# A change to a kernel

A Trainium2 kernel in raw Bass. Each change is traced through the code before it is run; then its result is given, and at the end why.

## The inputs

From the reference program:

~~~python
kernel_name = 'mk_gnn_preln_d2_gnn_r8_e1ab3c'
~~~

The reference program's inputs, by name, type and shape:

~~~text
x: float32 [12500, 32]
src: int32 [200000]
dst: int32 [200000]
edge_attr_16: float32 [200000, 16]
L0_gnn_Wf1: float32 [80, 64]
L0_gnn_bf1: float32 [64]
L0_gnn_Wf2: float32 [64, 64]
L0_gnn_bf2: float32 [64]
L0_gnn_Wn1: float32 [64, 64]
L0_gnn_bn1: float32 [64]
L0_gnn_Wn2: float32 [64, 32]
L0_gnn_bn2: float32 [32]
~~~

## The kernel

This version passes the check below. Parts that the changes do not touch are left out, as marked.

~~~python
from contextlib import ExitStack
import concourse.bass as bass
from concourse import mybir
P = 128
F32 = mybir.dt.float32
BF16 = mybir.dt.bfloat16
I32 = mybir.dt.int32
U32 = mybir.dt.uint32
ALU = mybir.AluOpType
ACT = mybir.ActivationFunctionType
AX = mybir.AxisListType.X
N, D, E, EA, HID = 12500, 32, 200000, 16, 64
NB = -(-N // P)
U = 4
R = 4
NBP = -(-(NB + 1) // (2 * U)) * 2 * U
NG = NBP // U
W = U * R
NI = -(-(-(-E // P) + NB) // W)
J = NI * W
EP = (-(-E // P) + W) * P
NP, NC = 125, E // 125
# ... lines 23 to 26 left out
JC = J // 4
DA, DB, HC = 13, 8, 800
EA_PARTS = 8
H3 = 3 * D
SW = 4
TW = -(-(-(-E // P)) // W)
# ... lines 33 to 39 stand in the diff
        self.eng, self.sem, self.n, self.base, self.tick = eng, sem, 0, 0, tick
    def link(self, ins):
        self.n += 1
        ins.then_inc(self.sem, 1)
        return self.n
    def wait(self, mark=None):
        self.eng.wait_ge(self.sem, self.base + (self.n if mark is None else mark))
        if self.tick is not None:
            self.eng.sem_inc(self.tick, 1)
    def step(self, ins):
        self.link(ins)
        self.wait()
def bcast(ap, n):
# ... lines 53 to 59 stand in the diff
        def sem(name):
            return ctx.enter_context(nc.semaphore(name))
        def sems(name, n):
            return [sem(f"{name}{i}") for i in range(n)]
        def dram(name, shape, dt=F32):
            return nc.dram_tensor(name, shape, dt).ap()
        by_d_sd = dram("by_d_sd", [EP, 2], I32)
# ... lines 67 to 73 stand in the diff
        iota_h = sb("iota_h", [P, P], BF16)
        iota_blk1 = sb("iota_blk1", [P, NB])
        ones = sb("ones", [P, P])
        ident = sb("ident", [P, P])
        before = sb("before", [P, P])
# ... lines 79 to 81 left out
        ident_h = sb("ident_h", [P, P], BF16)
        thr_row = sb("thr_row", [P, NB + 1])
# ... lines 84 to 89 left out
        hsum = sb("hsum", [DA * 8, DB])
# ... lines 91 to 98 stand in the diff
        wn1 = sb("wn1", [HID, HID])
        bn1c = sb("bn1c", [2 * HID, 1])
        wn2 = sb("wn2", [2 * HID, 2, D])
        bn2r = sb("bn2r", [1, D])
        xs = sb("xs", [P, NBP, D])
# ... lines 104 to 114 stand in the diff
        srec = [rest[:, w * W * REC:(w + 1) * W * REC].rearrange("p (t c) -> p t c", c=REC) for w in range(SW)]
        at_ = SW * W * REC
        accs = rest[:, at_:at_ + 2 * U * ACC].rearrange("p (k u c) -> p k u c", k=2, u=U)
# ... lines 118 to 127 left out
        wide = sb("wide", [P, 2, J])
        wide_flat = wide[:, :, :].rearrange("p k j -> p (k j)")
        A_, B_ = DA * HC // 2, DB * HC // 2
# ... lines 131 to 137 stand in the diff
        blk_i = tmp_flat[0:NP, 0:NC].bitcast(I32)
        digits = tmp_flat[0:NP, NC:2 * NC].bitcast(BF16).rearrange("p (k c) -> p k c", k=2)
        nblk = tmp_flat[0:NP, NC:NC + NC // 2].bitcast(BF16)
        later = tmp_flat[0:NP, NC + NC // 2:2 * NC].bitcast(BF16)
# ... lines 142 to 145 left out
        lt = sb("lt", [NP, NB + 1])
        first_i = sb("first_i", [NP, 1], I32)
        first_f = sb("first_f", [NP, 1])
# ... lines 149 to 169 left out
        blk = [sched[32 * k:32 * k + 1, :] for k in (2, 3)]
# ... lines 171 to 177 left out
        ohd_h = sb("ohd_h", [P, 2, U, P], BF16)
# ... lines 179 to 182 left out
        oht = sb("oht", [P, 2, U, P])
# ... lines 184 to 192 stand in the diff
        s_oh = [ohd[:, 0, :, :], ohd[:, 1, :, :], oht[:, 0, :, :], oht[:, 1, :, :]]
        src_row = sb("src_row", [P, SW, W])
        didx = sb("didx", [P, SW, W, 2], I32)
        h2g = ring_flat[:, LN_:LN_ + RING * W * D].rearrange("p (t f) -> p t f", f=D)
# ... lines 197 to 213 left out
        pb = [ctx.enter_context(nc.psum_tensor(f"bank{i}", [P, 512], F32)) for i in range(8)]
        x_in, w_in, nat_in = sem("x_in"), sem("w_in"), sem("nat_in")
        by_d_copied, ea_first, tail_written = sem("by_d_copied"), sem("ea_first"), sem("tail_written")
        tails_set = sem("tails_set")
        consts = sem("consts")
# ... lines 219 to 226 stand in the diff
        ld_nat, gs_ready = sems("ld_nat", 8), sem("gs_ready")
        hd_ps, cmb_ready, ohd32_ready = sem("hd_ps"), sem("cmb_ready"), sem("ohd32_ready")
        b1_ready = sem("b1_ready")
        hot_ready, hist_ps, hexp_ready, ncol_ps, ncol_ready = sem("hot_ready"), sem("hist_ps"), sem("hexp_ready"), sem("ncol_ps"), sem("ncol_ready")
        first_in, lt_ready, row_ps, row_ready, rows_in = sem("first_in"), sem("lt_ready"), sem("row_ps"), sem("row_ready"), sem("rows_in")
        start_ready = sem("start_ready")
        n_ready, tiles_ready, tend_ready = sem("n_ready"), sem("tiles_ready"), sem("tend_ready")
        ge_ready, sched_ps, sched_read, sched_done = sem("ge_ready"), sem("sched_ps"), sem("sched_read"), sem("sched_done")
        viol_ready, viol_in, flag_ready = sem("viol_ready"), sem("viol_in"), sem("flag_ready")
        fb_ld, fb_sc = sem("fb_ld"), sems("fb_sc", EA // 2 + 1)
        ld_sd, ld_ea, gat, sct = sems("ld_sd", R), sems("ld_ea", R), sems("gat", R), sems("sct", R)
# ... lines 238 to 240 left out
        pool_tick, act_tick, pe_tick, dve_tick = sem("pool_tick"), sem("act_tick"), sem("pe_tick"), sem("dve_tick")
# ... lines 242 to 253 left out
        gathered = sem("gathered")
# ... lines 255 to 274 left out
        def rounds_of(eng, n, body):
            body(0, True, False)
            with eng.Fori(1, n - 1) as i:
                body(i, False, False)
            body(n - 1, False, True)
        def span(eng, a, b, body):
            if b - a == 1:
                body(a, False, False)
            else:
                with eng.Fori(a, b) as i:
                    body(i, False, False)
        def ea_part(c):
            n = EP // EA_PARTS
            return tuple(t[:, c * n:(c + 1) * n].rearrange("f (a e) -> f a e", e=n // 16) for t in (by_d_ea, ea))
        @block.sync
# ... lines 290 to 313 stand in the diff
                        sp.wait_ge(relu_ready, i * R + r + 1 - R)
                    for u in range(U):
# ... lines 316 to 324 stand in the diff
            sp.dma_start(records[E:EP - W * P, :], tail_rec[0:EP - W * P - E, :]).then_inc(tail_written, 16)
            sp.dma_start(records[EP - W * P:EP, :].rearrange("(t p) f -> p t f", p=P), bcast_mid(tail_rec[:, :], W)).then_inc(tail_written, 16)
            with sp.Fori(1, NTW // 8) as s:
# ... lines 328 to 334 stand in the diff
            sp.wait_ge(tail_written, 32)
            def load_records(i, first, last):
                for w in range(SW):
                    at = nc.values_load_multi_w_load_instructions(
                        window[0:1, bass.ds(i * SW + w, 1)], engines=[sp.engine], min_val=0, max_val=EP - W * P,
                        skip_runtime_bounds_check_because="the schedule clamps it to this range")[1][0]
                    if not first:
                        sp.wait_ge(ssum_ready, (i * SW + w + 1) * R - SW * R)
                    sp.dma_start(srec[w], records[bass.ds(at, W * P), :].rearrange("(t p) c -> p t c", p=P)).then_inc(ld_srec[w], 16)
            rounds_of(sp, NI // SW, load_records)
            sp.wait_ge(h2_ready, 1)
            sp.dma_start(h2_rows.rearrange("(b p) f -> p b f", p=P), h[:, :, :]).then_inc(h2_written, 16)
            def load_dst(i, first, windows=SW):
                for w in range(windows):
                    if not first:
                        sp.wait_ge(gh[w], 16 * W * i)
# ... lines 351 to 356 left out
            sp.wait_ge(all_added, 1)
            sp.dma_start(out[0:N_FULL * P, :].rearrange("(b p) f -> p b f", p=P), xs[:, 0:N_FULL, :]).then_inc(y_out, 16)
# ... lines 359 to 366 stand in the diff
            ea_cols = ea[:, 0:E].rearrange("f (p c) -> p f c", p=NP)
            last_at = pool.to_reg(EA * EP - 1)
# ... lines 369 to 376 left out
            own.wait()
# ... lines 378 to 451 left out
        def _(pool):
# ... lines 453 to 476 left out
            pool.wait_ge(by_d_copied, 16)
            pool.wait_ge(flag_ready, 1)
            unsorted_edges = pool.value_load(flag[0:1, 0:1], min_val=0, max_val=1 << 20)
            with pool.If(unsorted_edges > 0):
                pool.wait_ge(ea_first, 16)
# ... lines 482 to 487 left out
            with nc.allow_non_contiguous_dma(reason="one index of each row"):
                pool.dma_start(first_i[:, :], by_d_sd[0:E, :].rearrange("(p c) k -> p c k", p=NP)[:, 0, 1:2]).then_inc(first_in, 16)
            pool.wait_ge(row_ready, 1)
# ... lines 491 to 511 stand in the diff
                pool.sem_inc(pool_tick, 1)
                pool.wait_ge(relu_ready, i * R + r + 1)
                pool.sem_inc(pool_tick, 1)
                for u in range(U):
                    nc.gpsimd.indirect_dma_start(
                        out=records, out_offset=bass.IndirectOffsetOnAxis(ap=pos[:, r, u:u + 1].bitcast(U32), axis=0),
                        in_=rec[:, r, u, :], in_offset=None, bounds_check=end, oob_is_err=False).then_inc(sct[r], 16)
# ... lines 519 to 533 stand in the diff
            def src_one_hots(i, first, last):
                for w in range(SW):
                    pool.wait_ge(src_rows_ready, i * SW + w + 1)
                    pool.sem_inc(pool_tick, 1)
                    nc.gpsimd.tensor_copy(src_row[:, w, :], pairs[:, bass.ds((i * SW + w) * W, W), 0]).then_inc(src_row_copied, 1)
# ... lines 539 to 575 left out
        def _(act):
            def copy_attributes(c):
                to, of = ea_part(c)
                act.dma_start(to, of).then_inc(ea_first if c == 0 else ea_copied, 16)
            act.dma_start(xs[:, 0:NB, :], x.rearrange("p (b f) -> p b f", f=D)).then_inc(x_in, 16)
            act.dma_start(by_d_sd.rearrange("(p c) f -> p (c f)", p=EP // P), sd.rearrange("(p c) f -> p (c f)", p=EP // P)).then_inc(by_d_copied, 16)
# ... lines 582 to 586 left out
            nc.scalar.activation(wf2T[:, :], pb[6][0:HID, 0:ACC], ACT.Copy).then_inc(wf2T_ready, 1)
# ... lines 588 to 593 left out
                copy_attributes(c)
# ... lines 595 to 639 stand in the diff
            def hidden(i, r, first):
                v = i * R + r + 1
                act.wait_ge(pre_ready, v)
                pre = pb[2][:, :].rearrange("p (u c) -> p u c", u=U)
                if not (first and r == 0):
                    act.wait_ge(sum_ready, v - 1)
                nc.scalar.activation(rf[:, :, 0:HID], pre[:, :, 0:HID], ACT.Relu)
                if not first:
                    act.wait_ge(sct[r], 16 * U * i)
                    act.sem_inc(act_tick, 1)
                nc.scalar.copy(rec[:, r, :, HID + 1:REC].bitcast(I32), rec_i[:, r, :, :])
                nc.scalar.activation(rec[:, r, :, 0:HID], pre[:, :, HID:P], ACT.Relu).then_inc(relu_ready, 1)
            def edges(i, first, last):
                for r in range(R):
                    hidden(i, r, first)
                    if r < R - 1:
                        transposed(i, r + 1)
                        expanded(i, r + 1)
                    elif not last:
                        transposed(i + 1, 0)
                        expanded(i + 1, 0)
# ... lines 661 to 663 left out
            def record_indices(i, first, last):
                for w in range(SW):
                    act.wait_ge(ld_srec[w], 16 * (i + 1))
                    act.sem_inc(act_tick, 1)
                    for r in range(R):
                        j0 = (i * SW + w) * W + r * U
                        at = four(act, e0[0], j0, W - 1)
# ... lines 671 to 683 left out
            nc.scalar.activation(stat[:, 1, :], stat[:, 1, :], ACT.Sqrt).then_inc(std2_ready, 1)
        @block.tensor
        def _(pe):
            def histogram(m):
                pe.wait_ge(hot_ready, m + 1)
# ... lines 689 to 694 left out
            nc.tensor.transpose(pb[6][0:HID, 0:ACC], wf2e[:, :], ident[0:ACC, 0:ACC]).then_inc(wf2T_ps, 1)
# ... lines 696 to 716 stand in the diff
                nc.tensor.matmul(pb[7][0:NB, 482:483], upto[0:NB, 0:NB], tile_col[:, 3:4], start=True, stop=True).then_inc(tend_ready, 1)
            def schedule(k, c):
                n = 1 - k
                w = n * (J // JC) + c
                if c == 0:
# ... lines 722 to 767 stand in the diff
                pe.wait_ge(ohd_ready, v)
                pe.sem_inc(pe_tick, 1)
                for u in range(U):
                    ins = nc.tensor.transpose(oht_ps[:, u * P:(u + 1) * P], ohd_h[:, r % 2, u, :], ident_h[:, :])
                ins.then_inc(tp_ready, 1)
            def expand(i, r, very_first=False):
                v = i * R + r + 1
                at = four(pe, blk[1], i * W + r * U, NB)
                if not very_first:
                    pe.wait_ge(cmb_ready, v - 1)
                    pe.sem_inc(pe_tick, 1)
                pe.wait_ge(oht_ready, v)
                pe.sem_inc(pe_tick, 1)
                for u in range(U):
# ... lines 782 to 801 stand in the diff
                o = ohs[:, r % 2, :, :]
                if not (first and r == 0):
                    pe.wait_ge(q_read, v - 1)
                    pe.sem_inc(pe_tick, 1)
# ... lines 806 to 812 left out
            def sums(i, r, first):
                v = i * R + r + 1
                if not (first and r == 0):
                    pe.wait_ge(acc_done, v - 1)
                    pe.sem_inc(pe_tick, 1)
                pe.wait_ge(relu_ready, v)
                pe.sem_inc(pe_tick, 1)
                pe.wait_ge(ohd32_ready, v)
# ... lines 821 to 849 stand in the diff
                    for r in range(R):
                        v = (i * SW + w) * R + r + 1
                        pe.wait_ge(soh_ready, v)
                        pe.sem_inc(pe_tick, 1)
                        pe.wait_ge(phot_ready, v)
                        pe.sem_inc(pe_tick, 1)
# ... lines 856 to 859 left out
            pe.wait_ge(relu_ready, NI * R)
            pe.wait_ge(acc_done, NI * R)
            rounds_of(pe, NI // SW, sum_records)
            nc.tensor.matmul(pb[7][:, 0:D], ones[0:1, :], bn2r[:, :], start=True, stop=True).then_inc(b1_ready, 1)
# ... lines 864 to 901 left out
            def sum_neighbours(i, first, last):
                for w in range(SW):
                    at = window_of(pe, ring_slot, (i * SW + w) * W, RING * W - 1)
# ... lines 905 to 917 left out
        def _(dve):
# ... lines 919 to 930 left out
            def scale_relu(std_sem):
                dve.wait_ge(std_sem, 1)
                own.step(nc.vector.reciprocal(stat[:, 0, :], stat[:, 1, :]))
                own.step(nc.vector.tensor_tensor(h[:, :, :], h[:, :, :], bcast(stat[:, 0, :], D), ALU.mult))
                return nc.vector.tensor_scalar(h[:, :, :], h[:, :, :], 0.0, None, ALU.max)
# ... lines 936 to 954 left out
            mean_of(own, xs, slice(0, NBP))
            dve.wait_ge(viol_in, 16)
            own.step(nc.vector.reduce_sum(flag_f[:, :], viol_row[:, :], axis=AX))
# ... lines 958 to 971 stand in the diff
            def digit_one_hots(m):
                cols = slice(m * HC, (m + 1) * HC)
                for a in range(DA):
                    nc.vector.tensor_scalar(hot_a[m][:, :, a, :], digits[:, 0, cols].rearrange("p (g k) -> p g k", k=8), float(a), None, ALU.is_equal)
# ... lines 976 to 986 stand in the diff
            nc.vector.scalar_tensor_tensor(start_col[:, :], row_f[:, :], float(NC), in_row[:, :], op0=ALU.mult, op1=ALU.add).then_inc(start_ready, 1)
            dve.wait_ge(start_ready, 1)
            for n, k in enumerate((1, 0)):
# ... lines 990 to 993 left out
                else:
# ... lines 995 to 997 left out
                    nc.vector.tensor_tensor(hexp[:, :, :], pick[:, :, :], bcast_mid(hsum[:, :], DA), ALU.mult).then_inc(hexp_ready, 1)
# ... lines 999 to 1005 left out
                own.wait()
# ... lines 1007 to 1010 left out
                nc.vector.tensor_tensor(tile_col[:, 3:4], tile_col[:, 3:4], edge_col[:, 3:4], ALU.mult).then_inc(tiles_ready, 1)
# ... lines 1012 to 1017 left out
                nc.vector.tensor_scalar(ge[:, :], jrow[:, :], tend[:, k:k + 1], None, ALU.is_ge).then_inc(ge_ready, 1)
# ... lines 1019 to 1028 stand in the diff
                    own.step(nc.vector.tensor_scalar(e0[k][:, :], e0f[:, :], top, None, ALU.min))
                    nc.vector.tensor_scalar(gs_row, e0[k][:, :], 7, RG - 1, ALU.arith_shift_right, ALU.bitwise_and).then_inc(gs_ready, 1)
                    dve.sem_inc(sched_done, 1)
                else:
# ... lines 1033 to 1035 left out
                    own.link(nc.vector.tensor_copy(window[:, :], first_))
                    own.step(nc.vector.tensor_tensor(steps[:, :, 1:W], steps[:, :, 1:W], bcast(first_, W - 1), ALU.subtract))
# ... lines 1038 to 1045 stand in the diff
                return [small[:, r % 2, m, :] for m in range(7)]
            def dst_row(i, r):
# ... lines 1048 to 1051 left out
                chain.wait(floats)
                row = chain.link(nc.vector.tensor_tensor(dloc, sdf[:, r % 2, :, 1], base_row[1][:, bass.ds(i * W + r * U, U)], ALU.subtract))
                return row
            def dst_one_hot(r, row):
                dloc, clamp, valid, key, off, skey, _ = small_of(r)
                chain.wait(row)
# ... lines 1058 to 1071 left out
            def add_step(dst, at, src, width, u):
                to = dst[:, bass.ds(at[u], 1), :].rearrange("p a c -> p (a c)")
# ... lines 1074 to 1088 left out
            def add_and_prepare(i, r, first, ahead):
                v = i * R + r + 1
                at = four(dve, blk[1], i * W + r * U, NB)
# ... lines 1092 to 1104 left out
                chain.wait(added)
                add_step(acc, at, pb[3], ACC, 3).then_inc(acc_done, 1)
            assert U == 4
            per = R * (8 + 3 + 3)
            def edges(i, first, last):
                chain.n, chain.base = FRONT, i * per
                for r in range(R):
                    positions(i, r, first)
                    ahead = (i, r + 2) if r < R - 2 else None if last else (i + 1, r + 2 - R)
                    add_and_prepare(i, r, first, ahead)
                assert last or chain.n == FRONT + per, (chain.n, FRONT, per)
            for r in range(2):
# ... lines 1117 to 1123 stand in the diff
            dve.wait_ge(pre_ready, NI * R)
# ... lines 1125 to 1135 left out
            def records_summed(i, first, last):
                schain.n = 0
                added = None
                for w in range(SW):
                    at = window_of(dve, blk[0], (i * SW + w) * W, NB)
# ... lines 1141 to 1183 left out
            def nodes(i, first, last):
# ... lines 1185 to 1191 left out
                for k in range(2):
                    to = xs[:, bass.ds((i * 2 + k) * U, U), :]
# ... lines 1194 to 1200 left out
            def neighbour_one_hot(i, w, r, u):
                col = bass.ds((i * SW + w) * W + r * U + u, 1)
                ins = nc.vector.tensor_tensor(s_oh[r][:, u, :], iota128[:, :], pairs[:, col, 0].broadcast_to([P, P]), ALU.is_equal)
                if u == U - 1:
                    ins.then_inc(noh_ready, 1)
            def neighbours(i, first, last):
                gchain.n = 0
                added = None
                for w in range(SW):
                    at = window_of(dve, blk[0], (i * SW + w) * W, NB)
# ... lines 1211 to 1236 left out
            rounds_of(dve, NI // SW, neighbours)
            dve.sem_inc(all_added, 1)
N_W = 7
# ... lines 1240 to 1245 stand in the diff
    from concourse.bass_utils import run_bass_kernel_spmd
    nc = bacc.Bacc("TRN2", target_bir_lowering=False, num_devices=1)
    w = {name: np.asarray(inputs[f"L0_gnn_{name}"]) for name in ("Wf1", "bf1", "Wf2", "bf2", "Wn1", "bn1", "Wn2", "bn2")}
# ... lines 1249 to 1258 stand in the diff
        wn2[k * HID:(k + 1) * HID, k, :] = w["Wn2"]
    sd = np.zeros((EP, 2), inputs["src"].dtype)
    sd[0:E, 0], sd[0:E, 1], sd[E:EP, 1] = inputs["src"], inputs["dst"], FAR
    ea = np.zeros((EA, EP), np.float32)
# ... lines 1263 to 1269 stand in the diff
    for name, a in laid.items():
        a = np.ascontiguousarray(a)
# ... lines 1272 to 1277 left out
~~~

## The check

Each version is built for the chip and then run in the instruction-level simulator with its race detector on. The run must end, and the outputs must be finite and agree with the reference within bounds. A version can fail by a data race, a semaphore race, a deadlock, NaN or inf, wrong values, a read of memory that it has not written, or a refusal by the build. The simulator fills memory that was never written with NaN and refuses most reads of bytes that still belong to an earlier tile. The race detector takes semaphore waits and drains, with what follows from them, as order. Queue order serves between TensorE's matmuls and transposes, except in the row-tile case below; on another engine it does not order a compute instruction's write after an earlier compute instruction's read, whatever the distance. It also counts as data races, when nothing orders them, two engines on one PSUM bank and 32-partition quadrant, reads included; two matmuls from different row tiles of one tiling mode into one bank and quadrant; and two Pool instructions in which different Q7 cores both read or both write the same 16 partitions, the cores being counted from each operand's start partition. A wait on an engine's compute instruction covers its earlier compute instructions. Most reads of SBUF or PSUM bytes last written under another tensor's name are refused, padding included.

## Change 1, to the kernel above

~~~diff
--- before.py
+++ after.py
@@ -33,7 +33,7 @@
 RING = 16
 RG = 8 * W
 NTW = TW
-assert NI % 8 == 0 and NTW % 8 == 2 and RG >= NB - 1 + 3 * U
+assert NI % 8 == 0 and NTW % 8 == 2
 assert E % 125 == 0 and JC <= 512 and J % 4 == 0 and NI % SW == 0 and TW < NI - SW and EP >= TW * W * P and EP // P - W < TW * W
 class Chain:
     def __init__(self, eng, sem, tick=None):
@@ -53,7 +53,7 @@
     return ap.unsqueeze(2).broadcast_to([ap.shape[0], ap.shape[1], n])
 def bcast_mid(ap, n):
     return ap.unsqueeze(1).broadcast_to([ap.shape[0], n, ap.shape[1]])
-def build(nc, x, sd, ea, w12_in, w3_in, wf2e_in, wn1_in, bn1_in, wn2_in, bn2_in, out):
+def build(nc, x, sd, ea, wdst_in, wsrc_in, wf2e_in, wn1_in, bn1_in, wn2_in, bn2_in, out):
     with ExitStack() as ctx:
         def sb(name, shape, dt=F32):
             return ctx.enter_context(nc.sbuf_tensor(name, shape, dt))
@@ -67,7 +67,7 @@
         by_d_ea = dram("by_d_ea", [EA, EP])
         fb_rows = dram("fb_rows", [NP, NB])
         fb_cols = dram("fb_cols", [NP, NB])
-        t2_rows = dram("t2_rows", [NBP * P, P])
+        h3_rows = dram("h3_rows", [NBP * P, H3], BF16)
         records = dram("records", [EP, REC])
         h2_rows = dram("h2_rows", [NBP * P, D])
         iota128 = sb("iota128", [P, P])
@@ -91,8 +91,8 @@
         hexp = sb("hexp", [DA * 8, DA, DB])
         ncol = sb("ncol", [NB, 1])
         tail_rec = sb("tail_rec", [P, REC])
-        w12 = sb("w12", [P, U, P])
-        w3 = sb("w3", [H3 + 1 + EA, P])
+        wdst = sb("wdst", [H3, P])
+        wsrc = sb("wsrc", [H3 + 1 + EA, P])
         wf2e = sb("wf2e", [ACC, HID])
         wf2T = sb("wf2T", [HID, ACC])
         wflow = sb("wflow", [ACC, 2, 2 * HID])
@@ -104,11 +104,13 @@
         stat = sb("stat", [P, 2, NBP])
         h3 = sb("h3", [P, NBP, H3], BF16)
         ring_flat = sb("ring", [P, RG * P])[:, :]
-        ring = ring_flat.rearrange("p (t c) -> p t c", c=P)
+        hring = ring_flat[:, 0:RG * H3 // 2].bitcast(BF16).rearrange("p (t c) -> p t c", c=H3)
         LN_ = NBP * D
         h = ring_flat[:, 0:LN_].rearrange("p (b f) -> p b f", f=D)
         lnt = ring_flat[:, LN_:2 * LN_].rearrange("p (b f) -> p b f", f=D)
         rest = ring_flat[:, 2 * LN_:RG * P]
+        cmb_dst = rest[0:H3, 0:2 * U * P].rearrange("p (k u n) -> p k u n", k=2, u=U)
+        assert RG * H3 // 2 <= 2 * LN_
         acc = sb("acc", [P, NBP, ACC])
         acc_flat = acc[:, :, :].rearrange("p b c -> p (b c)")
         jrow = sb("jrow", [NB, J])[:, :]
@@ -131,7 +133,6 @@
         hot_a = [t[0:NP, :].bitcast(BF16).rearrange("p (g a k) -> p g a k", a=DA, k=8)
                  for t in (ring_flat[:, LN_:LN_ + A_], ring_flat[:, LN_ + A_:LN_ + 2 * A_])]
         hot_b = [t[0:NP, :].bitcast(BF16).rearrange("p (b c) -> p b c", b=DB) for t in (acc_flat[:, 0:B_], wide_flat[:, 0:B_])]
-        ln_tmp = acc_flat[:, B_:B_ + LN_].rearrange("p (b f) -> p b f", f=D)
         assert LN_ + 2 * A_ <= RG * P and B_ + LN_ <= NBP * ACC and B_ <= 2 * J and NC == 2 * HC and HC % 8 == 0
         base_row = [wide[:, k, :] for k in range(2)]
         tmp_flat = acc_flat[:, B_:B_ + LN_]
@@ -184,9 +185,6 @@
         oht_h = oht[:, 0, :, :].rearrange("p u n -> p (u n)").bitcast(BF16).rearrange("p (k u n) -> p k u n", k=2, u=U)
         cmb_all = sb("cmb", [P, R, U, P])
         cmb = cmb_all[0:H3 + 1 + EA, :, :, :]
-        t2s = cmb_all[:, 0:2, :, :]
-        before_b = ohd_h[:, :, :, :].rearrange("p k u n -> p (k u n)").bitcast(F32)
-        hs, hT = (before_b[:, m * 2 * P:(m + 1) * 2 * P].rearrange("p (k n) -> p k n", k=2) for m in range(2))
         rf = sb("rf", [P, U, ACC])
         junk_d = ohd[:, :, :, :].rearrange("p k u n -> p (k u n)")[:, 0:NC // 2].bitcast(BF16)
         ge = oht[:, :, :, :].rearrange("p k u n -> p (k u n)")[0:NB, 0:J // 2].bitcast(BF16)
@@ -219,8 +217,7 @@
         pool_own, dve_own = sem("pool_own"), sem("dve_own")
         rearranged = sem("rearranged")
         var_ready, std_ready, h_ready = sem("var_ready"), sem("std_ready"), sem("h_ready")
-        hs_ready, hsT_ready, hT_ready, tab_ready = sem("hs_ready"), sem("hsT_ready"), sem("hT_ready"), sem("tab_ready")
-        t2s_ready, t2_written = sem("t2s_ready"), sems("t2_written", 2)
+        h3_written, base_copied, srcT_ps = sem("h3_written"), sem("base_copied"), sem("srcT_ps")
         r1_ready, r2_ready, hi_ready, mid_ready, lo_ready = sem("r1_ready"), sem("r2_ready"), sem("hi_ready"), sem("mid_ready"), sem("lo_ready")
         ea_copied = sem("ea_copied")
         ones_set = sem("ones_set")
@@ -290,24 +287,14 @@
         def _(sp):
             sp.dma_start(nat[:, :, :], sd[0:E, :].rearrange("(p c) k -> p c k", p=NP)).then_inc(nat_in, 16)
             sp.dma_start(row_next[0:NP - 1, :], sd[0:E, :].rearrange("(p c) k -> p c k", p=NP)[1:NP, 0, :]).then_inc(nat_in, 16)
-            for to, of in ((w12[:, :, :].rearrange("p u c -> p (u c)"), w12_in), (w3[:, :], w3_in), (wf2e[:, :], wf2e_in), (wn1[:, :], wn1_in),
+            for to, of in ((wdst[:, :], wdst_in), (wsrc[:, :], wsrc_in), (wf2e[:, :], wf2e_in), (wn1[:, :], wn1_in),
                            (bn1c[:, :], bn1_in), (wn2[:, :, :].rearrange("p k f -> p (k f)"), wn2_in), (bn2r[:, :], bn2_in)):
                 sp.dma_start(to, of).then_inc(w_in, 16)
-            def store_t2(i, first, last):
-                for k in range(2):
-                    sp.wait_ge(t2s_ready, i * 2 + k + 1)
-                    sp.dma_start(t2_rows[bass.ds((i * 2 + k) * (U * P), U * P), :].rearrange("(u p) f -> p u f", p=P),
-                                 t2s[:, k, :, :]).then_inc(t2_written[k], 16)
-            rounds_of(sp, NG // 2, store_t2)
-            sp.wait_ge(sched_done, 1)
-            sp.wait_ge(rearranged, 1)
-            sp.wait_ge(by_d_copied, 16)
-            sp.wait_ge(ea_first, 16)
             def load_sources(i, m):
                 sp.dma_start(sidx[:, m, :, :], by_d_sd[bass.ds(i * (W * P), W * P), :].rearrange("(t p) k -> p t k", p=P)).then_inc(ld_nat[m], 16)
             def load_edges(i, m, first, sources):
                 if sources:
-                    load_sources(i + 1, (m + 1) % 8)
+                    load_sources(i + 2, (m + 2) % 8)
                 for r in range(R):
                     at = four(sp, e0[1], i * W + r * U, EP - W * P)
                     if not first:
@@ -316,9 +303,16 @@
                         sp.dma_start(rec_i[:, r, u, :], by_d_sd[bass.ds(at[u], P), :]).then_inc(ld_sd[r], 16)
                     for u in range(U):
                         sp.dma_start(cmb[H3 + 1:H3 + 1 + EA, r, u, :], by_d_ea[:, bass.ds(at[u], P)]).then_inc(ld_ea[r], 16)
+            sp.wait_ge(rearranged, 1)
+            sp.wait_ge(by_d_copied, 16)
             load_sources(0, 0)
-            for k in range(2):
-                sp.wait_ge(t2_written[k], 16 * (NG // 2))
+            load_sources(1, 1)
+            sp.wait_ge(hi_ready, 1)
+            sp.wait_ge(mid_ready, 1)
+            sp.wait_ge(lo_ready, 1)
+            sp.dma_start(h3_rows.rearrange("(b p) f -> p b f", p=P), h3[:, :, :]).then_inc(h3_written, 16)
+            sp.wait_ge(sched_done, 1)
+            sp.wait_ge(ea_first, 16)
             for m in range(8):
                 load_edges(m, m, m == 0, True)
             sp.wait_ge(ea_copied, 16 * (EA_PARTS - 1))
@@ -328,7 +322,7 @@
                 for m in range(8):
                     load_edges(s * 8 + m, m, False, True)
             for m in range(8):
-                load_edges(NTW // 8 * 8 + m, m, False, m < NTW % 8 - 1)
+                load_edges(NTW // 8 * 8 + m, m, False, m < NTW % 8 - 2)
             sp.wait_ge(sched_done, 2)
             for r in range(R):
                 sp.wait_ge(sct[r], 16 * U * NI)
@@ -359,8 +353,7 @@
             sp.dma_start(out[N_FULL * P:N, :], xs[0:N_TAIL, N_FULL, :]).then_inc(y_out, 16)
             sp.wait_ge(y_out, 32)
             sp.wait_ge(h2_written, 16)
-            for k in range(2):
-                sp.wait_ge(t2_written[k], 16 * (NG // 2))
+            sp.wait_ge(h3_written, 16)
         FB_STEPS = 15
         def rearrange_edges(pool):
             sd_cols = sd[0:E, :].rearrange("(p c) k -> p c k", p=NP)
@@ -491,21 +484,19 @@
             nc.gpsimd.indirect_dma_start(
                 out=rows, out_offset=None, in_=by_d_sd[0:E, :].rearrange("(p c) k -> p (c k)", p=NP),
                 in_offset=bass.IndirectOffsetOnAxis(ap=row_i[:, :].bitcast(U32), axis=0)).then_inc(rows_in, 16)
-            for k in range(2):
-                pool.wait_ge(t2_written[k], 16 * (NG // 2))
             pool.wait_ge(rearranged, 1)
             nc.gpsimd.memset(cmb[H3:H3 + 1, :, :, :], 1.0).then_inc(ones_set, 1)
-            pool.wait_ge(mid_ready, 1)
             pool.wait_ge(hist_ps, 2)
-            pool.wait_ge(sched_done, 2)
+            pool.wait_ge(h3_written, 16)
             end = pool.to_reg(E - 1)
-            def gather_t2(s, m, r):
+            assert RG >= NB - 1 + U * LEAD
+            def gather_h3(s, m, r):
                 if r == 0:
                     pool.wait_ge(ld_nat[m], 16 * (s + 1))
                     pool.sem_inc(pool_tick, 1)
                 for u in range(U):
                     nc.gpsimd.indirect_dma_start(
-                        out=ring[:, m * W + r * U + u, :], out_offset=None, in_=t2_rows,
+                        out=hring[:, m * W + r * U + u, :], out_offset=None, in_=h3_rows,
                         in_offset=bass.IndirectOffsetOnAxis(ap=sidx[:, m, r * U + u, 0:1].bitcast(U32), axis=0)).then_inc(gat[r], 16)
             def scatter_records(i, r):
                 pool.wait_ge(pos_ready, i * R + r + 1)
@@ -519,15 +510,15 @@
             def edges(s, gathers):
                 for m in range(8):
                     for r in range(R):
-                        m2, r2 = m + (r + 2) // R, (r + 2) % R
+                        m2, r2 = m + (r + LEAD) // R, (r + LEAD) % R
+                        scatter_records(s * 8 + m, r)
                         if m2 < gathers:
-                            gather_t2(s + m2 // 8, m2 % 8, r2)
-                        scatter_records(s * 8 + m, r)
-            gather_t2(0, 0, 0)
-            gather_t2(0, 0, 1)
-            edges(0, 9)
+                            gather_h3(s + m2 // 8, m2 % 8, r2)
+            for g in range(LEAD):
+                gather_h3(0, g // R, g % R)
+            edges(0, 10)
             with pool.Fori(1, NTW // 8) as s:
-                edges(s, 9)
+                edges(s, 10)
             edges(NTW // 8, NTW % 8)
             pool.wait_ge(pre_ready, NI * R)
             pool.wait_ge(sum_ready, NI * R)
@@ -595,45 +586,27 @@
             act.wait_ge(var_ready, 1)
             nc.scalar.activation(stat[:, 1, :], stat[:, 1, :], ACT.Sqrt).then_inc(std_ready, 1)
             act.wait_ge(h_ready, 1)
-            def stage_h(i, k, first):
-                if not first:
-                    act.wait_ge(hsT_ready, i * 2 + k - 1)
-                    act.sem_inc(act_tick, 1)
-                nc.scalar.activation(hs[:, k, :].rearrange("p (u f) -> p u f", u=U), h[:, bass.ds((i * 2 + k) * U, U), :], ACT.Copy).then_inc(hs_ready, 1)
-            def tables(i, first, last):
-                for k in range(2):
-                    act.wait_ge(hsT_ready, i * 2 + k + 1)
-                    nc.scalar.activation(hT[:, k, :], pb[k][:, 0:P], ACT.Copy).then_inc(hT_ready, 1)
-                if not last:
-                    for k in range(2):
-                        stage_h(i + 1, k, False)
-                for k in range(2):
-                    act.wait_ge(tab_ready, i * 2 + k + 1)
-                    act.sem_inc(act_tick, 1)
-                    if not first:
-                        act.wait_ge(t2_written[k], 16 * i)
-                        act.sem_inc(act_tick, 1)
-                    nc.scalar.activation(t2s[:, k, :, :].rearrange("p u c -> p (u c)"), pb[2 + k][:, :], ACT.Copy).then_inc(t2s_ready, 1)
-            for k in range(2):
-                stage_h(0, k, True)
-            tables(0, True, False)
             nc.scalar.activation(h3[:, :, 0:D], h, ACT.Copy).then_inc(hi_ready, 1)
-            span(act, 1, 8, tables)
             act.wait_ge(r1_ready, 1)
-            nc.scalar.activation(h3[:, :, D:2 * D], ln_tmp, ACT.Copy).then_inc(mid_ready, 1)
-            span(act, 8, NG // 2 - 1, tables)
-            tables(NG // 2 - 1, False, True)
+            nc.scalar.activation(h3[:, :, D:2 * D], h, ACT.Copy).then_inc(mid_ready, 1)
             act.wait_ge(r2_ready, 1)
-            nc.scalar.activation(h3[:, :, 2 * D:H3], ln_tmp, ACT.Copy).then_inc(lo_ready, 1)
+            nc.scalar.activation(h3[:, :, 2 * D:H3], h, ACT.Copy).then_inc(lo_ready, 1)
+            for n, k in enumerate((1, 0)):
+                for c in range(J // JC):
+                    act.wait_ge(sched_ps, n * (J // JC) + c + 1)
+                    nc.scalar.activation(base_row[k][:, c * JC:(c + 1) * JC], pb[6][:, 0:JC], ACT.Copy).then_inc(base_copied, 1)
             def transposed(i, r):
                 v = i * R + r + 1
                 act.wait_ge(tp_ready, v)
                 nc.scalar.activation(oht_h[:, r % 2, :, :].rearrange("p u n -> p (u n)"), oht_ps, ACT.Copy).then_inc(oht_ready, 1)
             def expanded(i, r):
                 v = i * R + r + 1
+                act.wait_ge(srcT_ps, v)
+                act.sem_inc(act_tick, 1)
+                nc.scalar.activation(cmb[0:H3, r, :, :].rearrange("p u n -> p (u n)"), pb[5][0:H3, :], ACT.Copy)
                 act.wait_ge(hd_ps, v)
                 act.sem_inc(act_tick, 1)
-                nc.scalar.activation(cmb[0:H3, r, :, :].rearrange("p u n -> p (u n)"), pb[1][0:H3, :], ACT.Copy).then_inc(cmb_ready, 1)
+                nc.scalar.activation(cmb_dst[:, r % 2, :, :].rearrange("p u n -> p (u n)"), pb[1][0:H3, :], ACT.Copy).then_inc(cmb_ready, 1)
                 act.wait_ge(ohd_ready, v)
                 act.sem_inc(act_tick, 1)
                 nc.scalar.activation(ohd[:, r % 2, :, :], ohd_h[:, r % 2, :, :], ACT.Copy).then_inc(ohd32_ready, 1)
@@ -696,21 +669,6 @@
             pe.wait_ge(wf2T_ready, 1)
             nc.tensor.matmul(pb[6][0:ACC, 0:HID], wf2T[:, :], wn1[:, :], start=True, stop=True).then_inc(wflow_ps, 1)
             pe.wait_ge(wflow_ready, 1)
-            def transpose_h(i, k):
-                pe.wait_ge(hs_ready, i * 2 + k + 1)
-                nc.tensor.transpose(pb[k][:, 0:P], hs[:, k, :], ident[:, :]).then_inc(hsT_ready, 1)
-            def tables(i, first, last):
-                for k in range(2):
-                    if not first:
-                        pe.wait_ge(t2s_ready, i * 2 + k - 1)
-                        pe.sem_inc(pe_tick, 1)
-                    pe.wait_ge(hT_ready, i * 2 + k + 1)
-                    for u in range(U):
-                        ins = nc.tensor.matmul(pb[2 + k][:, u * P:(u + 1) * P], hT[:, k, :], w12[:, u, :], start=True, stop=True)
-                    ins.then_inc(tab_ready, 1)
-                if not last:
-                    for k in range(2):
-                        transpose_h(i + 1, k)
             def tile_counts(k):
                 n = 1 - k
                 pe.wait_ge(tiles_ready, n + 1)
@@ -722,46 +680,30 @@
                     pe.wait_ge(ge_ready, n + 1)
                 if w > 0:
                     pe.wait_ge(sched_read, w)
+                    pe.sem_inc(pe_tick, 1)
+                    pe.wait_ge(base_copied, w)
                 cols = ge[:, c * JC:(c + 1) * JC]
                 nc.tensor.matmul(pb[6][:, 0:JC], c128[:, :], cols, start=True, stop=True)
                 nc.tensor.matmul(pb[7][0:1, HCOL:HCOL + JC], slack_h[:, k:k + 1], cols, start=True, stop=True).then_inc(sched_ps, 1)
             pe.wait_ge(lt_ready, 1)
             nc.tensor.matmul(pb[7][0:NB + 1, 484:485], lt[:, :], ones[0:NP, 0:1], start=True, stop=True).then_inc(row_ps, 1)
-            transpose_h(0, 0)
-            transpose_h(0, 1)
-            tables(0, True, False)
-            span(pe, 1, 4, tables)
             histogram(0)
-            tables(4, False, False)
             histogram(1)
             pe.wait_ge(start_ready, 1)
             nc.tensor.matmul(pb[7][0:NB, 481:482], ident[0:NB + 1, 1:NB + 1], start_col[:, :], start=True, stop=True).then_inc(n_ready, 1)
-            tables(5, False, False)
             tile_counts(1)
-            tables(6, False, False)
-            schedule(1, 0)
-            schedule(1, 1)
-            tables(7, False, False)
-            schedule(1, 2)
-            schedule(1, 3)
-            tables(8, False, False)
+            for c in range(J // JC):
+                schedule(1, c)
             pe.wait_ge(hexp_ready, 1)
             nc.tensor.matmul(pb[7][0:NB, 483:484], hexp[:, :, :].rearrange("p a b -> p (a b)")[:, 0:NB], ones[0:DA * 8, 0:1],
                              start=True, stop=True).then_inc(ncol_ps, 1)
-            tables(9, False, False)
             pe.wait_ge(ncol_ready, 1)
             nc.tensor.matmul(pb[7][:, 0:NB], ncol[:, 0:1].broadcast_to([NB, P]), before[0:NB, 0:NB], start=True, stop=True)
             nc.tensor.matmul(pb[7][0:NB, 480:481], before[0:NB, 0:NB], ncol[:, :], start=True, stop=True)
             nc.tensor.matmul(pb[7][0:NB, 481:482], upto[0:NB, 0:NB], ncol[:, :], start=True, stop=True).then_inc(n_ready, 1)
-            tables(10, False, False)
             tile_counts(0)
-            tables(11, False, False)
-            schedule(0, 0)
-            schedule(0, 1)
-            tables(12, False, True)
-            schedule(0, 2)
-            schedule(0, 3)
-            pe.wait_ge(t2s_ready, NG)
+            for c in range(J // JC):
+                schedule(0, c)
             q = pb[4][:, 0:(U + 1) * NB].rearrange("p (u b) -> p u b", b=NB)
             def transposes(i, r):
                 v = i * R + r + 1
@@ -782,20 +724,25 @@
                     ins = nc.tensor.matmul(pb[1][0:H3, u * P:(u + 1) * P], h3[:, bass.ds(at[u], 1), :].rearrange("p a c -> p (a c)"), oht_h[:, r % 2, u, :],
                                            start=True, stop=True)
                 ins.then_inc(hd_ps, 1)
-            def hidden(i, r, gathered):
-                v = i * R + r + 1
+            def transpose_sources(i, r, gathered):
                 at = four(pe, gs_row, i * W + r * U, RG - 1)
                 if gathered:
                     pe.wait_ge(gat[r], 16 * U * (i + 1))
                     pe.sem_inc(pe_tick, 1)
+                for u in range(U):
+                    ins = nc.tensor.matmul(pb[5][0:H3, u * P:(u + 1) * P], hring[:, bass.ds(at[u], 1), :].rearrange("p a c -> p (a c)"), ident_h[:, :],
+                                           start=True, stop=True)
+                ins.then_inc(srcT_ps, 1)
+            def hidden(i, r):
+                v = i * R + r + 1
                 pe.wait_ge(ld_ea[r], 16 * U * (i + 1))
                 pe.sem_inc(pe_tick, 1)
                 pe.wait_ge(cmb_ready, v)
                 pe.sem_inc(pe_tick, 1)
                 for u in range(U):
                     p = pb[2][:, u * P:(u + 1) * P]
-                    nc.tensor.matmul(p, ident[:, :], ring[:, bass.ds(at[u], 1), :].rearrange("p a c -> p (a c)"), start=True, stop=False)
-                    ins = nc.tensor.matmul(p, cmb[:, r, u, :], w3[:, :], start=False, stop=True)
+                    nc.tensor.matmul(p, cmb_dst[:, r % 2, u, :], wdst[:, :], start=True, stop=False)
+                    ins = nc.tensor.matmul(p, cmb[:, r, u, :], wsrc[:, :], start=False, stop=True)
                 ins.then_inc(pre_ready, 1)
             def counts(i, r, first):
                 v = i * R + r + 1
@@ -821,29 +768,32 @@
                 for u in range(U):
                     ins = nc.tensor.matmul(pb[3][:, u * ACC:(u + 1) * ACC], ohd[:, r % 2, u, :], rf[:, u, :], start=True, stop=True)
                 ins.then_inc(sum_ready, 1)
-            def edges(i, first, last, gathered=True):
+            def edges(i, first, last, gathered=True, next_gathered=True):
                 for r in range(R):
-                    hidden(i, r, gathered)
-                    if r < R - 1:
-                        transposes(i, r + 1)
-                    elif not last:
-                        transposes(i + 1, 0)
+                    hidden(i, r)
+                    j, k, more = (i, r + 1, gathered) if r < R - 1 else (i + 1, 0, next_gathered)
+                    if not last or r < R - 1:
+                        transposes(j, k)
+                        transpose_sources(j, k, more)
                     counts(i, r, first)
-                    if r < R - 1:
-                        expand(i, r + 1)
-                    elif not last:
-                        expand(i + 1, 0)
+                    if not last or r < R - 1:
+                        expand(j, k)
                     sums(i, r, first)
             pe.wait_ge(ones_set, 1)
+            pe.wait_ge(sched_read, 2 * (J // JC))
+            pe.wait_ge(base_copied, 2 * (J // JC))
+            pe.wait_ge(sched_done, 2)
             transposes(0, 0)
+            transpose_sources(0, 0, True)
             pe.wait_ge(lo_ready, 1)
             expand(0, 0, True)
             edges(0, True, False)
-            with pe.Fori(1, NTW) as i:
+            with pe.Fori(1, NTW - 1) as i:
                 edges(i, False, False)
+            edges(NTW - 1, False, False, True, False)
             with pe.Fori(NTW, NI - 1) as i:
-                edges(i, False, False, False)
-            edges(NI - 1, False, True, False)
+                edges(i, False, False, False, False)
+            edges(NI - 1, False, True, False, False)
             def sum_records(i, first, last):
                 for w in range(SW):
                     at = window_of(pe, e0[0], (i * SW + w) * W, W - 1)
@@ -958,14 +908,18 @@
             nc.vector.tensor_copy(flag[:, :], flag_f[:, :]).then_inc(flag_ready, 1)
             spread_of(own, xs, slice(0, NBP), lnt)
             nc.vector.tensor_scalar(stat[:, 1, :], stat[:, 1, :], 1.0 / D, 1e-5, ALU.mult, ALU.add).then_inc(var_ready, 1)
-            dve.wait_ge(first_in, 16)
-            own.step(nc.vector.tensor_copy(first_f[:, :], first_i[:, :]))
-            nc.vector.tensor_scalar(lt[:, :], thr_row[0:NP, :], first_f[:, 0:1], None, ALU.is_gt).then_inc(lt_ready, 1)
-            scale_relu(std_ready).then_inc(h_ready, 1)
             own.step(nc.vector.tensor_scalar(blk_i, nat[:, :, 0], 10, None, ALU.arith_shift_right))
             own.step(nc.vector.tensor_copy(digits[:, 0, :], blk_i))
             own.step(nc.vector.tensor_scalar(blk_i, nat[:, :, 0], 7, 7, ALU.arith_shift_right, ALU.bitwise_and))
             own.step(nc.vector.tensor_copy(digits[:, 1, :], blk_i))
+            dve.wait_ge(std_ready, 1)
+            own.step(nc.vector.reciprocal(stat[:, 0, :], stat[:, 1, :]))
+            scaled = own.link(nc.vector.tensor_tensor(h[:, :, :], h[:, :, :], bcast(stat[:, 0, :], D), ALU.mult))
+            dve.wait_ge(first_in, 16)
+            own.step(nc.vector.tensor_copy(first_f[:, :], first_i[:, :]))
+            nc.vector.tensor_scalar(lt[:, :], thr_row[0:NP, :], first_f[:, 0:1], None, ALU.is_gt).then_inc(lt_ready, 1)
+            own.wait(scaled)
+            nc.vector.tensor_scalar(h[:, :, :], h[:, :, :], 0.0, None, ALU.max).then_inc(h_ready, 1)
             dve.wait_ge(row_ps, 1)
             own.step(nc.vector.tensor_scalar(row_f[:, :], pb[7][0:NB + 1, 484:485], -1.0, 0.0, ALU.add, ALU.max))
             nc.vector.tensor_copy(row_i[:, :], row_f[:, :]).then_inc(row_ready, 1)
@@ -976,11 +930,13 @@
                 for b in range(DB):
                     ins = nc.vector.tensor_scalar(hot_b[m][:, b, :], digits[:, 1, cols], float(b), None, ALU.is_equal)
                 ins.then_inc(hot_ready, 1)
+            dve.wait_ge(hi_ready, 1)
+            nc.vector.tensor_tensor(h, h, h3[:, :, 0:D], ALU.subtract).then_inc(r1_ready, 1)
             digit_one_hots(0)
+            dve.wait_ge(r1_ready, 1)
+            dve.wait_ge(mid_ready, 1)
+            nc.vector.tensor_tensor(h, h, h3[:, :, D:2 * D], ALU.subtract).then_inc(r2_ready, 1)
             digit_one_hots(1)
-            dve.wait_ge(hot_ready, 2)
-            dve.wait_ge(hi_ready, 1)
-            nc.vector.tensor_tensor(ln_tmp, h, h3[:, :, 0:D], ALU.subtract).then_inc(r1_ready, 1)
             dve.wait_ge(rows_in, 16)
             own.step(nc.vector.tensor_scalar(junk_d[0:NB + 1, :], rows.rearrange("p (c k) -> p c k", k=2)[:, :, 1], thr_col[:, 0:1], 0.0, ALU.is_lt, ALU.add,
                                              accum_out=in_row[:, :]))
@@ -1019,10 +975,10 @@
                 for c in range(J // JC):
                     dve.wait_ge(sched_ps, n * (J // JC) + c + 1)
                     s = slice(c * JC, (c + 1) * JC)
-                    nc.vector.tensor_copy(base_row[k][:, s], pb[6][:, 0:JC])
-                    nc.vector.tensor_scalar(blk[k][:, s], pb[6][0:1, 0:JC], 1.0 / P, None, ALU.mult)
                     nc.vector.tensor_copy(e0f[:, s], pb[7][0:1, HCOL:HCOL + JC]).then_inc(sched_read, 1)
                 dve.wait_ge(sched_read, (n + 1) * (J // JC))
+                dve.wait_ge(base_copied, (n + 1) * (J // JC))
+                own.link(nc.vector.tensor_scalar(blk[k][:, :], base_row[k][0:1, :], 1.0 / P, None, ALU.mult))
                 own.step(nc.vector.scalar_tensor_tensor(e0f[:, :], jrow[0:1, :], float(P), e0f[:, :], op0=ALU.mult, op1=ALU.add))
                 top = float(EP - W * P)
                 if k == 1:
@@ -1038,8 +994,6 @@
                     own.step(nc.vector.tensor_scalar(steps[:, :, 0:1], steps[:, :, 0:1], 0.0, None, ALU.mult))
                     nc.vector.tensor_scalar(e0[k][:, :], e0f[:, :], 1.0 / P, None, ALU.mult).then_inc(sched_done, 1)
             dve.wait_ge(sched_done, 2)
-            dve.wait_ge(mid_ready, 1)
-            nc.vector.tensor_tensor(ln_tmp, ln_tmp, h3[:, :, D:2 * D], ALU.subtract).then_inc(r2_ready, 1)
             chain = Chain(dve, dve_d)
             q = pb[4][:, 0:(U + 1) * NB].rearrange("p (u b) -> p u b", b=NB)
             def small_of(r):
@@ -1117,7 +1071,6 @@
                 src_one_hot(r, dst_one_hot(r, dst_row(0, r)))
             FRONT = chain.n
             assert FRONT == 16
-            dve.wait_ge(lo_ready, 1)
             own.step(nc.vector.memset(acc[:, :, :], 0.0))
             rounds(dve, edges)
             schain = Chain(dve, dve_s)
@@ -1240,6 +1193,7 @@
 HCOL = 64
 FILL_FIRST, FILL_ROUND = 24, 2
 DVE_HOT, POOL_HOT = (0, 2), (1, 3)
+LEAD = 7
 def kernel(**inputs):
     import numpy as np
     import concourse.bacc as bacc
@@ -1249,10 +1203,7 @@
     first, second, edge = w["Wf1"][0:D], w["Wf1"][D:2 * D], w["Wf1"][2 * D:2 * D + EA]
     x = np.zeros((NB * P, D), np.float32)
     x[0:N] = inputs["x"]
-    w12 = np.zeros((P, U, P), np.float32)
-    for u in range(U):
-        w12[u * D:(u + 1) * D, u, :] = np.concatenate([second, first], axis=1)
-    as_dst = np.concatenate([first, second], axis=1)
+    as_src, as_dst = np.concatenate([second, first], axis=1), np.concatenate([first, second], axis=1)
     twice = np.concatenate([w["bf1"], w["bf1"]])[None, :]
     wn2 = np.zeros((2 * HID, 2, D), np.float32)
     for k in range(2):
@@ -1263,7 +1214,7 @@
     ea[:, 0:E] = np.asarray(inputs["edge_attr_16"]).T
     laid = {"x": x.reshape(NB, P, D).transpose(1, 0, 2).reshape(P, NB * D),
             "sd": sd, "ea": ea,
-            "w12": w12.reshape(P, U * P), "w3": np.concatenate([as_dst, as_dst, as_dst, twice, np.concatenate([edge, edge], axis=1)], axis=0),
+            "wdst": np.concatenate([as_dst] * 3, axis=0), "wsrc": np.concatenate([as_src, as_src, as_src, twice, np.concatenate([edge, edge], axis=1)], axis=0),
             "wf2e": np.concatenate([w["Wf2"], w["bf2"][None, :]], axis=0), "wn1": w["Wn1"],
             "bn1": np.concatenate([w["bn1"], w["bn1"]])[:, None], "wn2": wn2.reshape(2 * HID, 2 * D), "bn2": w["bn2"][None, :]}
     arrays, args = {}, []
~~~

### Trace

1. Hunks in order.
- The `RG` assert loses its lead term. `build` takes `wdst_in`, `wsrc_in`.
- DRAM `t2_rows` becomes BF16 `h3_rows`. `w12`, `w3` become `wdst` [96,128], `wsrc` [113,128].
- `ring` becomes `hring`, a bf16 view of `ring_flat`; `cmb_dst` is cut from `rest`; `ln_tmp`, `t2s`, `hs`, `hT` go.
- Semaphores: the table ones go; `h3_written`, `base_copied`, `srcT_ps` come.
- SP drops `store_t2`, writes `h3_rows`, and loads sources two steps ahead.
- Pool gathers `h3_rows` with `LEAD`, after the scatter instead of before it.
- ACT drops the tables, splits `h` in place, copies `pb[6]` into `base_row`, and copies `pb[5]` into `cmb`, `pb[1]` into `cmb_dst`.
- PE drops the tables, adds `transpose_sources` on `pb[5]`, and changes `hidden` and `edges`.
- DVE reorders scaling, subtracts in place, and forms `blk` from `base_row`. `LEAD = 7`. The host lays out the new weights.

2. Constants: NB=98, NBP=104, W=16, NI=104, J=1664, JC=416, NTW=98, RG=128. The new assert asks 128 >= 97+28=125, so it holds. `hring` occupies 128*48=6144 words, and `2*LN_` is 6656, so that assert holds too. `cmb_dst` is words 6656 to 7679, clear of `hring`.

3. Does the in-place split race? `hi` reads `h` and increments `hi_ready`; DVE waits it before `tensor_tensor(h, h, h3[:, :, 0:D]...)`. `mid` waits `r1_ready`; DVE waits `r1_ready` and `mid_ready` before the second subtraction; `lo` waits `r2_ready`. SP stores `h3` after hi, mid and lo. Each edge has its semaphore.

4. Scaling: `scaled = own.link(...)` is followed by a step on `first_f`, then `own.wait(scaled)` before the max. The step's wait already covers the link, since a wait on a later compute instruction of the engine covers its earlier compute instructions. `h_ready` follows the max.

5. Schedule: PE writes `pb[6]` and `pb[7]`, with one increment of `sched_ps`. ACT reads bank 6 and DVE reads bank 7, so the two readers do not share a bank. For w>0 PE waits `sched_read` and `base_copied` at w. DVE waits `base_copied` at 4 and then 8 before reading `base_row[k][0:1, :]`. `hot_b[1]` also lies in `wide`, but ACT writes after `sched_ps`, which PE posts after `histogram(1)`. No gap appears.

6. Do the gathers overwrite live data under `hring`? `h` is words 0 to 3327, `lnt` follows to 6655, and `hot_a` begins at word 3328. Pool waits `hist_ps` 2 and `h3_written` 16; the store comes after `lo_ready`. All readers are finished. `cmb_dst` overlaps `hot_a`, but ACT writes it after `hd_ps`, issued by PE later than the histograms.

7. Ring slot reuse: after `scatter_records` of group g, which waits `relu_ready` g+1, Pool gathers group g+7, tiles 4g+28 to 4g+31. These replace tiles 4g-100 to 4g-97. A later step j>=4g+4 reads tiles no lower than j-97, the clamped padding steps at the end aside, hence 4g-93. The replaced tiles are dead, and group g's PE read is behind `relu_ready`.

8. Supply of `sidx`: before the first edges, sources 0 and 1 are loaded; `load_edges(i)` loads i+2. The gather following scatter (i,1) is the first for i+2, since 1+7=8. SP reaches the start of `load_edges(i)` without needing that gather. At the end, i=95 loads 97, the final call has `m < 0`, and `edges(12, 2)` stops gathers after step 97. PE stops awaiting `gat` from step 98, via `next_gathered` False at 97. Counts balance; no deadlock.

9. `pb[5]` reuse: `transpose_sources` for g+1 follows `hidden(g)`, which waits `cmb_ready` g+1. ACT posts that after copying both `pb[5]` and `pb[1]` for g, so the read is over. `cmb[0:H3, r]` for g+4 is written by ACT after `srcT_ps` v, posted after `hidden` of g+3 on PE, so the read of slot r is done. `cmb_dst[:, r % 2]` likewise: `hd_ps` for g+2 is issued after `hidden(g+1)`. Operands: both matmuls of a `hidden` group contract from partition 0, over 96 and 113 rows, and the transposing matmul takes bf16 on both sides. The home of `oht_ps` is left out, so its bank cannot be compared with `pb[5]`.

10. Which semaphore marks a gather? `gather_h3` ends in `.then_inc(gat[r], 16)`, four DMAs per group, 64 in all. `gat` is still `sems("gat", R)`, so four semaphores, and group g and group g+4 share one. Question: can both be in flight at once?

11. By hand at the start: `for g in range(LEAD): gather_h3(0, g // R, g % R)` issues groups 0 to 6. Groups 0 and 4 both increment `gat[0]`; 1 and 5 share `gat[1]`; 2 and 6 share `gat[2]`. Between groups 0 and 4 the only wait is `ld_nat[1]` 16, which comes from SP's load of `sidx` and has nothing to do with gather completion. PE's first wait is `gat[0] >= 16 * U * 1`, that is 64. Eight DMAs with up to 128 increments can be outstanding on that count.

12. Can group 4's increments meet the wait for group 0? The Trainium skill's DMA page says each of up to 16 SDMA engines adds its own one, completion is not FIFO per issuing engine, and two DMAs in flight on one semaphore can let the wait pass before the earlier one has landed. It asks for one semaphore per in-flight slot. Being issued from one Pool queue does not order their increments on that semaphore.

13. Middle trip: group g+4 is issued after scatter g-3, which waits `relu_ready` g-2. That shows group g-3's gathers landed, but not group g's. So `gat[r] >= 64*(i+1)` for group g is ambiguous throughout the gathered loop. Before the change, group g+2 was issued after scatter g-1, which had proved group g-2 on the same semaphore complete; the lead of two stayed within four semaphores. Seven does not. The other partial counts are guarded: `ld_nat` has eight semaphores and two loads ahead, and `ea_first` is separate from `ea_copied`. Nothing else in the path, neither `ones_set` nor `sched_done` 2, waits on the gathers.

14. Weighing: buffer reuse, banks and counts close where printed, so no earlier fault is found. The one fault is the shared `gat[r]` with groups g and g+4 outstanding, present from the first groups on any schedule. Its consequence is that PE may read `hring` slots not yet landed, but the detector should name the wait that different increments can meet first. The forecast is a semaphore race on `gat`; a pass would require the detector to treat Pool-queue completions as ordered, which the skill denies.

Verdict before the run: it fails with a semaphore race (chance of passing: 14 in 100).

### Result

The version failed with a semaphore race.

~~~text
SemaphoreRace: PE (I-12378) waits for semaphore $182 gat0 >= 64, which can be met by Pool (I-4998) (incremented it to 16), Pool (I-5001) (incremented it to 32), Pool (I-5004) (incremented it to 48), Pool (I-5007) (incremented it to 64) and also by Pool (I-5048) (incremented it to 80), Pool (I-5051) (incremented it to 96), Pool (I-5054) (incremented it to 112), Pool (I-5057) (incremented it to 128): on hardware the wait may pass after either.
~~~

## Trying a fix

Steps 10 to 13 found it: PE I-12378 waits `gat0 >= 64` for group 0, whose gathers I-4998 to I-5007 count 16 to 64; group 4's, I-5048 to I-5057, count 80 to 128. Pool must await the older group on `gat[r]` before issuing the next.

~~~diff
--- before.py
+++ after.py
@@ -514,6 +514,11 @@
                         scatter_records(s * 8 + m, r)
                         if m2 < gathers:
+                            pool.wait_ge(gat[r2], 16 * U * (s * 8 + m2))
+                            pool.sem_inc(pool_tick, 1)
                             gather_h3(s + m2 // 8, m2 % 8, r2)
             for g in range(LEAD):
+                if g >= R:
+                    pool.wait_ge(gat[g % R], 16 * U * (g // R))
+                    pool.sem_inc(pool_tick, 1)
                 gather_h3(0, g // R, g % R)
             edges(0, 10)
~~~

Every gather of step k on `gat[r]` now follows all 64*k earlier increments, so PE's wait for step k-1 cannot be met by it. The Pool waits name gathers already issued, so they cannot deadlock. `LEAD` stays 7 and no semaphore is added. `m2` is at least 1, so every count is positive. The remaining risk is a fault that the race hid, such as a bank clash on `pb[5]`, whose other users are partly left out. Chance of passing: 82 in 100.

The patched version passed the check.

The run confirms that Pool's waits on `gat` order the gathers that share a semaphore and bring no deadlock; the patched version was not run on a chip. The patch cures the fault and keeps `LEAD = 7`. It gives up having two groups outstanding on one semaphore: Pool, with its later scatters, holds until group g+3 has landed before it issues g+7. Eight semaphores, with PE's waits alternating by step, would be another place to mend; that was not tried.

## Why change 1 failed

The deciding rule, from the Trainium skill's DMA page, is that two DMAs in flight on one semaphore can let a wait pass before the earlier one has landed. A later increment is harmless once it is ordered after the wait, or after the increments that the wait counts. Before the change the lead of two gave the first order: scatter g-1 came before gather g+2, and had proved group g-2 read.

The hazard exists on a chip too: PE could read stale `hring` slots.

The trace in hindsight. The forecast was right, by the real cause. Steps 10 to 13 decided it, and they hold. Step 1 is loose on one point that decides nothing: the early assert loses its whole `RG` term, which returns before `gather_h3` with `U * LEAD` in place of `3 * U`.

Step 9 left one doubt, that the bank of `oht_ps` is not printed. The patched version adds only Pool's waits on `gat` and their ticks, so in the simulator the other new accesses, `pb[5]` and the in-place split of `h` included, raise no fault; that settles nothing about the chip. The stale read by PE in step 14 was not seen in a run.

To carry over. When a prefetch distance for DMAs grows, compare it with the number of completion semaphores in the rotation. Where a wait stops at the count of one group, the next group's increments on that semaphore must be ordered after that wait, or after the increments that it counts. The order may come from the consumer's wait or from one on any other queue, the issuing queue's own included.
